# A change to a kernel

A Trainium2 kernel in raw Bass. Each change is traced through the code before it is run; then its result is given, and at the end why.

## The inputs

From the reference program:

~~~python
kernel_name = 'mk_hybrid_d1_jaxref_r8_28cec6'
~~~

The reference program's inputs, by name, type and shape:

~~~text
L0_attn_a_x: float32 [4, 512, 256]
L0_attn_a_w_y: float32 [256, 256]
L0_attn_a_b_y: float32 [256]
L0_attn_a_w_x: float32 [256, 256]
L0_attn_a_b_x: float32 [256]
L0_attn_a_conv_w: float32 [4, 256]
L0_attn_a_conv_b: float32 [256]
L0_attn_a_a_param: float32 [256]
L0_attn_a_w_ig: float32 [256, 256]
L0_attn_a_b_ig: float32 [256]
L0_attn_a_w_ag: float32 [256, 256]
L0_attn_a_b_ag: float32 [256]
L0_attn_a_w_out: float32 [256, 256]
L0_attn_a_b_out: float32 [256]
L0_attn_b_wq: float32 [256, 256]
L0_attn_b_wk: float32 [256, 256]
L0_attn_b_wv: float32 [256, 256]
L0_attn_b_tau: float32 [1]
L0_attn_b_nu: float32 [1]
L0_ffn_gate_w: float32 [16, 256]
L0_ffn_w1: float32 [16, 256, 176]
L0_ffn_w2: float32 [16, 176, 256]
L0_ffn_sw1: float32 [1, 256, 176]
L0_ffn_sw2: float32 [1, 176, 256]
~~~

## The kernel

This version passes the check below. Parts that the changes do not touch are left out, as marked.

~~~python
from contextlib import ExitStack
import concourse.bass as bass
import numpy as np
from concourse import mybir
ALU = mybir.AluOpType
ACT = mybir.ActivationFunctionType
F32 = mybir.dt.float32
F32R = mybir.dt.float32r
BF16 = mybir.dt.bfloat16
U32 = mybir.dt.uint32
I32 = mybir.dt.int32
AX_X = mybir.AxisListType.X
P = 128
B, T, D = 4, 512, 256
KD = D // P
TT = T // P
L = 256
TAPS = 4
E, H, TOPK = 16, 176, 2
G = 4
GS = E // G
NCH = -(-(E + 1) * H // P)
NROUTED = E * H // P
HID = NCH * P
assert E * H == NROUTED * P
HEADS, HD = 16, 16
HH = HEADS // 2
HP = HH // 2
HW = HH * HD
PAIR = 2
LN_EPS = 1e-5
L2_EPS = 1e-8
TOP_EPS = 1e-20
NEG = -1.0e30
NVEC = 10
(V_BY, V_BX, V_CB, V_AP, V_BIG, V_BAG, V_CW) = range(7)
MATS_A = 5
M_Y, M_X, M_IG, M_AG, M_OUT = range(MATS_A)
class Count:
    def __init__(self):
        self.n = {}
    def next(self, name, by=1):
        self.n[name] = self.n.get(name, 0) + by
        return self.n[name]
    def before(self, name):
        n = self.n.get(name, 0)
        self.n[name] = n + 1
        return n
def weave(main, n_main, side, n_side):
    done = 0
    for i in range(n_main):
        next(main)
        while done * n_main < (i + 1) * n_side:
            next(side)
            done += 1
    for rest in (main, side):
        assert next(rest, "end") == "end"
def run_all(steps):
    for _ in steps:
        pass
def hybrid_kernel(nc, x, mats_a, w_qkv, gate_w, w1, w2, vecs, b_out, tau, nu, sel, out):
    ctx = ExitStack()
    with ctx:
        def sb(name, shape, dt=F32, on=ctx):
            return on.enter_context(nc.sbuf_tensor(name, shape, dt))
        sems = []
        def sem(name):
            s = ctx.enter_context(nc.semaphore(name))
            sems.append(s)
            return s
        banks = [ctx.enter_context(nc.psum_tensor(f"bank{i}", [P, 512], F32)) for i in range(8)]
# ... lines 72 to 80 left out
        identb = sb("identb", [P, P], BF16)
        maskb = sb("maskb", [P, P], BF16)
        mv = sb("mv", [P, PAIR, TT, 2])
        stats = sb("stats", [P, TT, 6])
# ... lines 85 to 96 left out
        QA = B
        W1Q, W2Q = HID // QA, NCH // QA
        a_ctx = ExitStack()
        with a_ctx:
            def sba(name, shape, dt=F32):
                return sb(name, shape, dt, a_ctx)
# ... lines 103 to 204 left out
            CH = [(b, m) for b in range(PAIR) for m in range(2)]
# ... lines 206 to 297 left out
                        def link(ins):
                            ins.then_inc(a_self, 1)
                            dve.wait_ge(a_self, n.next("self"))
# ... lines 301 to 405 left out
        Z, CWB, ACC, SC, TP, OV = banks[0], banks[1], banks[2:4], banks[4:6], banks[6], banks[7]
        wqkv = [sb(f"wqkv{i}", [P, KD, 3 * D], F32R) for i in range(2)]
        xs = sb("xs", [P, PAIR, TT, D])
# ... lines 409 to 416 left out
        ov = big[:, 0:HW]
# ... lines 418 to 433 left out
        raw = sb("raw", [P, TT, 3 * HW])
        nrm = sb("nrm", [P, TT, 3 * HH])
        nrt = sb("nrt", [P, TT, 3 * HH])
        nry = sb("nry", [P, TT, 3 * HH])
        vt = raw[:, :, 2 * HW:]
        stq = sb("stq", [P, HH, 4, HD], F32R)
        stk = sb("stk", [P, HH, 4, HD], F32R)
        qT = sb("qT", [P, HP, T], F32R)
        kT = sb("kT", [P, HP, T], F32R)
        pr = sb("pr", [P, 2, T])
        sq = pr[:, :, 0:3 * HW]
        prT = sb("prT", [P, 2, T])
        nmax = sb("nmax", [P, 2])
        den = sb("den", [P, 2, HH])
        rden = sb("rden", [P, HH])
        UNITS = [(qt, h) for qt in range(TT) for h in range(HH)]
        NU = len(UNITS)
        N_EXPERTS = 3 * (NCH + 2)
        N_LN, N_ROUTE, N_FIN = 6, 8, 4
        N_PREP = 2 * TT + 6
        N_HALF = N_PREP + NU + 4
        X_EXPERTS, X_ATTENTION = 2, 2 * TT
        def evacuates(u):
            return "dve" if u % 3 == 2 else "act"
        c_qkv, c_hi, c_lo, c_pool = (sem(name) for name in ("c_qkv", "c_hi", "c_lo", "c_pool"))
        with nc.Block() as block:
            @block.gpsimd
            def _(pool):
                pool.memset(tri[:, :, :], 1.0).then_inc(c_pool, 1)
                pool.iota(iot[:, :], pattern=[[1, E]], base=0, channel_multiplier=0,
                          allow_small_or_imprecise_dtypes=True).then_inc(c_pool, 1)
                pool.wait_ge(c_pool, 2)
                pool.affine_select(out=tri[:, :, :], in_=tri[:, :, :], compare_op=ALU.is_gt, fill=0.0,
# ... lines 467 to 473 left out
            def _(act):
                for kk in range(KD):
                    act.wait_ge(c_qkv, 16 * (kk + 1))
                    act.activation(wqkv[0][:, kk, :], stage_q[:, kk, :], ACT.Copy).then_inc(c_hi, 1)
            @block.vector
            def _(dve):
                for kk in range(KD):
                    dve.wait_ge(c_hi, kk + 1)
                    dve.tensor_tensor(wqkv[1][:, kk, :], stage_q[:, kk, :], wqkv[0][:, kk, :].bitcast(F32),
                                      ALU.subtract).then_inc(c_lo, 1)
        clear()
        (x_in, x_out, self_dve, self_pool, ln_stats, rstd_ok, xn_ok, xt_ps, xt_hi, xt_lo, rt_ps,
         rt_exp, comb_ok, ct_ps, ct_ok, z_full, tanh_ok, z_used, c_full, t_ok, th_ok, tl_ok, o_done, acc_out,
         fin_ps, x_upd, qkv_ps, sq_ok, raw_ok, sq_used, st_ok, stT_ps, qkT_ok, sc_ps,
         max_ok, p_ok, pT_ps, pT_ok, pv_ps, ov_free) = (
            sem(name) for name in (
                "x_in", "x_out", "self_dve", "self_pool", "ln_stats", "rstd_ok", "xn_ok",
                "xt_ps", "xt_hi", "xt_lo", "rt_ps", "rt_exp", "comb_ok", "ct_ps", "ct_ok", "z_full", "tanh_ok",
                "z_used", "c_full", "t_ok", "th_ok", "tl_ok", "o_done", "acc_out", "fin_ps", "x_upd", "qkv_ps",
                "sq_ok", "raw_ok", "sq_used", "st_ok", "stT_ps", "qkT_ok", "sc_ps",
                "max_ok", "p_ok", "pT_ps", "pT_ok", "pv_ps", "ov_free"))
        def round_of_two(norm, route, experts, finish, half):
            def attention(b):
                yield from finish(b)
                yield from norm(b)
                yield from half(b, 0)
                yield from half(b, 1)
                yield from norm(b)
                yield from route(b)
            def norm_route(b):
                yield from norm(b)
                yield from route(b)
            n_attention = N_FIN + 2 * N_LN + 2 * N_HALF + N_ROUTE
            for _ in norm_route(0):
                pass
            weave(experts(0), N_EXPERTS, norm_route(1), N_LN + N_ROUTE)
            weave(experts(1), N_EXPERTS, attention(0), n_attention)
            weave(experts(0), N_EXPERTS, attention(1), n_attention)
            weave(experts(1), N_EXPERTS, finish(0), N_FIN)
            for _ in finish(1):
                pass
        with nc.Fori(0, B // PAIR) as it:
            with nc.Block() as block:
                @block.sync
                def _(sp):
# ... lines 519 to 521 left out
                    for b in range(PAIR):
                        sp.wait_ge(x_upd, PAIR * (X_EXPERTS + X_ATTENTION) + (b + 1) * X_EXPERTS)
                        sp.dma_start(out_rows[bass.ds(it * PAIR + b, 1), :, :, :].rearrange("o p t d -> (o p) t d"),
                                     xs[:, b, :, :]).then_inc(x_out, 16)
                    sp.wait_ge(x_out, 16 * PAIR)
                @block.tensor
                def _(pe):
# ... lines 529 to 533 left out
                    def norm(b):
                        for _ in range(3):
                            yield
                        pe.wait_ge(xn_ok, n.next("xn", TT))
                        for kk in range(KD):
                            for t in range(TT):
                                last = pe.transpose(SC[kk][:, t * P:(t + 1) * P], xn[:, t, kk * P:(kk + 1) * P], ident[:, :])
                            last.then_inc(xt_ps, 1)
                            yield
                        pe.wait_ge(xt_lo, n.next("xt_lo", KD))
                        yield
                    def route(b):
                        for t in range(TT):
                            tok = slice(t * P, (t + 1) * P)
                            for kk in range(KD):
                                last = split_product(TP[:, t * E:(t + 1) * E], (xTh[b][:, kk, tok], xTl[b][:, kk, tok]),
                                                     (gw[0][:, kk, :], gw[1][:, kk, :]), kk == 0, kk == KD - 1)
                        last.then_inc(rt_ps, 1)
                        for _ in range(N_ROUTE - 2):
                            yield
                        pe.wait_ge(comb_ok, n.next("comb"))
                        for t in range(TT):
                            last = pe.transpose(TP[0:2 * E, t * P:(t + 1) * P], cc[:, t, :].bitcast(F32), ident[:, :])
                        last.then_inc(ct_ps, 1)
                        yield
                        yield
                    def experts(b):
                        pe.wait_ge(ct_ok, n.next("ct"))
                        inst = n.before("experts")
                        for c in range(NCH + 2):
                            g = inst * NCH + c
                            if c < NCH:
                                hid = slice(c * P, (c + 1) * P)
                                if g:
                                    pe.wait_ge(z_used, g)
                                for kk in range(KD):
                                    last = split_product(Z[:, :], (w1h[:, kk, hid], w1l[:, kk, hid]),
                                                         (xTh[b][:, kk, :], xTl[b][:, kk, :]), kk == 0, kk == KD - 1)
                                last.then_inc(z_full, 1)
                            if c < NROUTED:
                                if g:
                                    pe.wait_ge(t_ok, g)
                                pe.matmul(CWB[:, :], selr[:, c * P:(c + 1) * P], cT[b][:, :], start=True, stop=True).then_inc(c_full, 1)
                            yield
                            if c >= 2:
                                if c == 2 and inst:
                                    pe.wait_ge(acc_out, KD * inst)
                                pe.wait_ge(tl_ok, g - 1)
                            for m in range(KD):
                                if c >= 2:
                                    k = g % 2
                                    last = split_product(ACC[m][:, :], (w2h[:, c - 2, m * P:(m + 1) * P], w2l[:, c - 2, m * P:(m + 1) * P]),
                                                         (tvh[:, k, :], tvl[:, k, :]), c == 2, c == NCH + 1)
                                    if m == KD - 1:
                                        last.then_inc(o_done, 1)
                                yield
                    def finish(b):
                        yield
                        pe.wait_ge(acc_out, n.next("acc", KD))
                        for j in range(2):
                            for t in range(2):
                                for kk in range(KD):
                                    last = pe.transpose(SC[j][:, t * D + kk * P:t * D + (kk + 1) * P],
                                                        yT[:, kk, (2 * j + t) * P:(2 * j + t + 1) * P], ident[:, :])
                            last.then_inc(fin_ps, 1)
                            yield
                        yield
                    def half(b, hf):
                        cols = slice(hf * 3 * HW, (hf + 1) * 3 * HW)
                        for i in range(N_PREP):
                            if i < TT:
                                t = i
                                if t >= 2:
                                    pe.wait_ge(raw_ok, n.n.get("raw", 0) + t - 1)
                                tok = slice(t * P, (t + 1) * P)
                                for kk in range(KD):
                                    last = split_product(SC[t % 2][:, 0:3 * HW], (xTh[b][:, kk, tok], xTl[b][:, kk, tok]),
                                                         (wqkv[0][:, kk, cols], wqkv[1][:, kk, cols]), kk == 0, kk == KD - 1)
                                last.then_inc(qkv_ps, 1)
                            if i == TT:
                                n.next("raw", TT)
                            if i >= TT + 6:
                                t = i - TT - 6
                                pe.wait_ge(st_ok, n.next("st", 2))
                                k = n.n.get("qkT", 0) + 2 * t
                                if k:
                                    pe.wait_ge(qkT_ok, k)
                                for bank, st in ((TP, stq), (OV, stk)):
                                    rows = st[:, :, :, :].bitcast(F32).rearrange("p (j h) f d -> p j (h f d)", h=2)
                                    if bank is OV and t == 0 and n.n.get("ov", 0):
                                        pe.wait_ge(ov_free, n.n["ov"])
                                    for j in range(HP):
                                        last = pe.transpose(bank[:, j * P:(j + 1) * P], rows[:, j, :], ident[:, :])
                                    last.then_inc(stT_ps, 1)
                            yield
                        pe.wait_ge(qkT_ok, n.next("qkT", 2 * TT))
                        for u in range(NU + 4):
                            if 3 <= u < NU + 3:
                                pe.wait_ge(pT_ok, n.next("pT"))
                            if 2 <= u < NU + 2:
                                qt, h = UNITS[u - 2]
                                pe.wait_ge(p_ok, n.next("p"))
                                for j in range(qt + 1):
                                    last = pe.transpose(TP[:, j * P:(j + 1) * P], pr[:, u % 2, j * P:(j + 1) * P], ident[:, :])
                                last.then_inc(pT_ps, 1)
                            if u < NU:
                                qt, h = UNITS[u]
                                w = (qt + 1) * P
                                r = slice((h % 2) * 64, (h % 2) * 64 + 64)
                                pe.matmul(SC[u % 2][:, 0:w], qT[r, h // 2, qt * P:(qt + 1) * P], kT[r, h // 2, 0:w],
                                          start=True, stop=False)
                                pe.matmul(SC[u % 2][:, w - P:w], identb[:, :], maskb[:, :], start=False, stop=True).then_inc(sc_ps, 1)
                            if 3 <= u < NU + 3:
                                qt, h = UNITS[u - 3]
                                if h == 0 and n.before("ov"):
                                    pe.wait_ge(ov_free, n.n["ov"] - 1)
                                for j in range(qt + 1):
                                    last = pe.matmul(OV[:, h * HD:(h + 1) * HD], prT[:, (u - 3) % 2, j * P:(j + 1) * P],
                                                     vt[:, j, h * HD:(h + 1) * HD], start=(j == 0), stop=(j == qt))
                                last.then_inc(pv_ps, 1)
                            yield
                    round_of_two(norm, route, experts, finish, half)
                @block.scalar
                def _(act):
                    n = Count()
                    def norm(b):
                        for _ in range(3):
                            yield
                        for kk in range(KD):
                            act.wait_ge(xt_ps, n.next("xt"))
                            act.activation(xTh[b][:, kk, :], SC[kk][:, :], ACT.Copy).then_inc(xt_hi, 1)
                            yield
                        yield
                    def route(b):
                        act.wait_ge(rt_ps, n.next("rt"))
                        act.activation(score[:, :, :, :].rearrange("p t g e -> p (t g e)"), TP[:, 0:TT * E], ACT.Exp,
                                       scale=-1.0).then_inc(rt_exp, 1)
                        for _ in range(N_ROUTE - 2):
                            yield
                        act.wait_ge(ct_ps, n.next("ct"))
                        act.activation(cT[b][:, :], TP[0:2 * E, :], ACT.Copy).then_inc(ct_ok, 1)
                        yield
                        yield
                    def experts(b):
                        inst = n.before("experts")
                        for c in range(NCH + 2):
                            g = inst * NCH + c
                            if 1 <= c <= NCH:
                                act.wait_ge(t_ok, g)
                                if g >= 3:
                                    act.wait_ge(o_done, g - 2)
                                act.activation(tvh[:, (g - 1) % 2, :], tv[:, (g - 1) % 2, :], ACT.Copy).then_inc(th_ok, 1)
                            yield
                            if c < NCH:
                                act.wait_ge(z_full, g + 1)
                                act.activation(th[:, g % 2, :], Z[:, :], ACT.Tanh, scale=0.5).then_inc(tanh_ok, 1)
                            yield
                            yield
                    def finish(b):
                        act.wait_ge(o_done, n.next("fin", NCH))
                        act.activation(yT[:, 0, :], ACC[0][:, :], ACT.Copy).then_inc(acc_out, 1)
                        for _ in range(N_FIN):
                            yield
                    def half(b, hf):
                        for i in range(N_PREP):
                            if 1 <= i <= TT:
                                t = i - 1
                                act.wait_ge(qkv_ps, n.next("qkv"))
                                g = n.before("sq")
                                if g >= 2:
                                    act.wait_ge(sq_used, g - 1)
                                act.activation(sq[:, t % 2, :], SC[t % 2][:, 0:3 * HW], ACT.Square).then_inc(sq_ok, 1)
                                act.activation(raw[:, t, :], SC[t % 2][:, 0:3 * HW], ACT.Copy).then_inc(raw_ok, 1)
                            if i >= TT + 6:
                                t = i - TT - 6
                                for bank, dst in ((TP, qT), (OV, kT)):
                                    act.wait_ge(stT_ps, n.next("stT"))
                                    act.activation(dst[:, :, t * P:(t + 1) * P],
                                                   bank[:, :].rearrange("p (j q) -> p j q", j=HP), ACT.Copy).then_inc(qkT_ok, 1)
                            yield
                        for u in range(NU + 4):
                            if 2 <= u < NU + 2:
                                qt, h = UNITS[u - 2]
                                k = n.next("pT")
                                if evacuates(u - 2) == "act":
                                    act.wait_ge(pT_ps, k)
                                    act.activation(prT[:, u % 2, 0:(qt + 1) * P], TP[:, 0:(qt + 1) * P], ACT.Copy).then_inc(pT_ok, 1)
                            if 1 <= u <= NU:
                                qt, h = UNITS[u - 1]
                                w, k = (qt + 1) * P, (u - 1) % 2
                                act.wait_ge(max_ok, n.next("max"))
                                act.activation(pr[:, k, 0:w], SC[k][:, 0:w], ACT.Exp, bias=nmax[:, k:k + 1],
                                               accum_out=den[:, qt % 2, h:h + 1]).then_inc(p_ok, 1)
                            yield
                    round_of_two(norm, route, experts, finish, half)
                @block.gpsimd
                def _(pool):
                    n = Count()
                    def norm(b):
                        pool.wait_ge(ln_stats, n.next("ln", TT))
                        pool.tensor_scalar(vare[:, :], mv[:, 0, :, 1], LN_EPS, None, ALU.add).then_inc(self_pool, 1)
                        pool.wait_ge(self_pool, n.next("self"))
                        pool.tensor_tensor(rstd[:, 0, :], vare[:, :], mhalf[:, :], ALU.pow).then_inc(rstd_ok, 1)
                        for _ in range(N_LN):
                            yield
                    def route(b):
                        for _ in range(N_ROUTE):
                            yield
                    def experts(b):
                        for _ in range(N_EXPERTS):
                            yield
                    def finish(b):
                        for _ in range(N_FIN):
                            yield
                    def half(b, hf):
                        for _ in range(N_HALF):
                            yield
                    round_of_two(norm, route, experts, finish, half)
                @block.vector
                def _(dve):
                    n = Count()
                    def link(ins):
                        ins.then_inc(self_dve, 1)
                        dve.wait_ge(self_dve, n.next("self"))
                    def norm(b):
                        if n.n.get("upd", 0):
                            dve.wait_ge(x_upd, n.n["upd"])
                        else:
                            dve.wait_ge(x_in, 16 * PAIR)
                        for t in range(TT):
                            link(dve.bn_stats(stats[:, t, :], xs[:, b, t, :]))
                            dve.bn_aggr(mv[:, 0, t, :], stats[:, t, :]).then_inc(ln_stats, 1)
                        yield
                        dve.wait_ge(rstd_ok, n.next("rstd"))
                        for t in range(TT):
                            dve.tensor_scalar(xn[:, t, :], xs[:, b, t, :], mv[:, 0, t, 0:1], rstd[:, 0, t:t + 1],
                                              ALU.subtract, ALU.mult).then_inc(xn_ok, 1)
                        yield
                        yield
                        for kk in range(KD):
                            dve.wait_ge(xt_hi, n.next("xt"))
                            dve.tensor_tensor(xTl[b][:, kk, :], SC[kk][:, :], xTh[b][:, kk, :].bitcast(F32),
                                              ALU.subtract).then_inc(xt_lo, 1)
                            yield
                        yield
                    def route(b):
                        flat = score[:, :, :, :].rearrange("p t g e -> p (t g e)")
                        dve.wait_ge(rt_exp, n.next("rt"))
                        link(dve.tensor_scalar(flat, flat, 1.0, None, ALU.add))
                        link(dve.reciprocal(flat, flat))
                        dve.tensor_tensor(pmx[:, :, :, :], score[:, :, :, 0:2], score[:, :, :, 2:4], ALU.max)
                        link(dve.tensor_tensor(pmn[:, :, :, :], score[:, :, :, 0:2], score[:, :, :, 2:4], ALU.min))
                        dve.tensor_tensor(gsum[:, :, :], pmx[:, :, :, 0], pmx[:, :, :, 1], ALU.max)
                        dve.tensor_tensor(gbest[:, :, :], pmx[:, :, :, 0], pmx[:, :, :, 1], ALU.min)
                        link(dve.tensor_tensor(pmn[:, :, :, 0], pmn[:, :, :, 0], pmn[:, :, :, 1], ALU.max))
                        link(dve.tensor_tensor(gbest[:, :, :], gbest[:, :, :], pmn[:, :, :, 0], ALU.max))
                        link(dve.tensor_tensor(gsum[:, :, :], gsum[:, :, :], gbest[:, :, :], ALU.add))
                        yield
                        shape = [P, TT, G, G]
                        other = gsum[:, :, :].unsqueeze(2).broadcast_to(shape)
                        own = gsum[:, :, :].unsqueeze(3).broadcast_to(shape)
                        dve.tensor_tensor(gcmp[:, :, :, :], other, own, ALU.is_gt)
                        link(dve.tensor_tensor(gcm2[:, :, :, :], other, own, ALU.is_ge))
                        link(dve.tensor_tensor(gcm2[:, :, :, :], gcm2[:, :, :, :],
                                               tri[:, :, :].unsqueeze(1).broadcast_to(shape), ALU.mult))
                        link(dve.tensor_tensor(gcmp[:, :, :, :], gcmp[:, :, :, :], gcm2[:, :, :, :], ALU.max))
                        link(dve.tensor_reduce(gbest[:, :, :], gcmp[:, :, :, :], AX_X, ALU.add))
                        link(dve.tensor_scalar(gbest[:, :, :], gbest[:, :, :], 2.0, None, ALU.is_lt))
                        link(dve.tensor_tensor(score[:, :, :, :], score[:, :, :, :],
                                               gbest[:, :, :].unsqueeze(3).broadcast_to([P, TT, G, GS]), ALU.mult))
                        yield
                        rows = score[:, :, :, :].rearrange("p t g e -> p t (g e)")
                        for t in range(TT):
                            link(dve.max(top8[:, t, :], rows[:, t, :]))
                        for t in range(TT):
                            last = dve.max_index(idx8[:, t, :], top8[:, t, :], rows[:, t, :])
                            if t == TT - 1:
                                link(last)
                        yield
                        dve.tensor_copy(idxf[:, :, :], idx8[:, :, 0:TOPK])
                        link(dve.tensor_tensor(wsum[:, :], top8[:, :, 0], top8[:, :, 1], ALU.add))
                        link(dve.tensor_scalar(wsum[:, :], wsum[:, :], TOP_EPS, None, ALU.add))
                        link(dve.reciprocal(wsum[:, :], wsum[:, :]))
                        link(dve.scalar_tensor_tensor(out=wtop[:, :, :], in0=top8[:, :, 0:TOPK], scalar=0.5,
                                                      in1=wsum[:, :].unsqueeze(2).broadcast_to([P, TT, TOPK]),
                                                      op0=ALU.mult, op1=ALU.mult))
                        yield
                        wide = [P, TT, E]
                        for j, c in enumerate((cw, cw2)):
                            link(dve.tensor_tensor(c[:, :, :], iot[:, :].unsqueeze(1).broadcast_to(wide),
                                                   idxf[:, :, j:j + 1].broadcast_to(wide), ALU.is_equal))
                            link(dve.tensor_tensor(c[:, :, :], c[:, :, :], wtop[:, :, j:j + 1].broadcast_to(wide), ALU.mult))
                        link(dve.tensor_tensor(cw[:, :, :], cw[:, :, :], cw2[:, :, :], ALU.add))
                        link(dve.tensor_copy(cc[:, :, 0:E], cw[:, :, :]))
                        dve.tensor_tensor(cc[:, :, E:2 * E], cw[:, :, :], cc[:, :, 0:E].bitcast(F32), ALU.subtract).then_inc(comb_ok, 1)
                        for _ in range(N_ROUTE - 4):
                            yield
                    def experts(b):
                        inst = n.before("experts")
                        for c in range(NCH + 2):
                            g = inst * NCH + c
                            k = g % 2
                            yield
                            if 1 <= c <= NCH:
                                dve.wait_ge(th_ok, g)
                                dve.tensor_tensor(tvl[:, 1 - k, :], tv[:, 1 - k, :], tvh[:, 1 - k, :].bitcast(F32),
                                                  ALU.subtract).then_inc(tl_ok, 1)
                            if c < NCH:
                                dve.wait_ge(tanh_ok, g + 1)
                                dve.scalar_tensor_tensor(out=th[:, k, :], in0=th[:, k, :], scalar=1.0, in1=Z[:, :],
                                                         op0=ALU.add, op1=ALU.mult).then_inc(z_used, 1)
                            yield
                            if c < NCH:
                                dve.wait_ge(z_used, g + 1)
                                if c < NROUTED:
                                    dve.wait_ge(c_full, n.next("c"))
                                    dve.tensor_tensor(tv[:, k, :], th[:, k, :], CWB[:, :], ALU.mult).then_inc(t_ok, 1)
                                else:
                                    dve.tensor_scalar(tv[:, k, :], th[:, k, :], 0.5, None, ALU.mult).then_inc(t_ok, 1)
                            yield
                    def finish(b):
                        dve.wait_ge(o_done, n.next("fin", NCH))
                        dve.tensor_copy(yT[:, 1, :], ACC[1][:, :]).then_inc(acc_out, 1)
                        yield
                        for j in range(2):
                            dve.wait_ge(fin_ps, n.next("fin_ps"))
                            rows = xs[:, b, 2 * j:2 * j + 2, :].rearrange("p t d -> p (t d)")
                            dve.tensor_tensor(rows, SC[j][:, :], rows, ALU.add).then_inc(x_upd, 1)
                            n.next("upd")
                            yield
                        yield
                    def half(b, hf):
                        def heads(ap):
                            return ap.rearrange("p (h d) -> p h d", d=HD)
                        def stack(t):
                            dve.wait_ge(raw_ok, n.n["raw"])
                            link(dve.tensor_tensor(heads(raw[:, t, :]), heads(raw[:, t, :]),
                                                   nrt[:, t, :].unsqueeze(2).broadcast_to([P, 3 * HH, HD]), ALU.mult))
                            k = n.n.get("stT", 0) + 2 * t
                            if k:
                                dve.wait_ge(stT_ps, k)
                            for st, first, step, c in ((stq, (0, 1), 2, 0), (stk, (0, 2), 1, HW)):
                                both = heads(raw[:, t, c:c + HW]).unsqueeze(2).broadcast_to([P, HH, 2, HD])
                                hi = st[:, :, first[0]:first[0] + step + 1:step, :]
                                lo = st[:, :, first[1]:first[1] + step + 1:step, :]
                                link(dve.tensor_copy(hi, both))
                                dve.tensor_tensor(lo, both, hi.bitcast(F32), ALU.subtract).then_inc(st_ok, 1)
                        n.next("raw", TT)
                        for step in range(N_PREP):
                            i = step - 1
                            if 0 <= i < TT:
                                dve.wait_ge(sq_ok, n.next("sq"))
                                dve.tensor_reduce(nrm[:, i, :], heads(sq[:, i % 2, :]), AX_X, ALU.add).then_inc(sq_used, 1)
                                dve.wait_ge(sq_used, n.next("sq_used"))
                                if i == TT - 1:
# ... lines 889 to 901 left out
                                    link(dve.reciprocal(nrt[:, :, :], nrt[:, :, :]))
                                    link(dve.tensor_scalar(nrt[:, :, 0:HH], nrt[:, :, 0:HH], taub[:, 0:1], None, ALU.mult))
                            if TT + 4 <= i < 2 * TT + 4:
                                stack(i - TT - 4)
                            yield
                        n.next("stT", 2 * TT)
                        for u in range(NU + 4):
                            if 1 <= u <= NU:
                                qt, h = UNITS[u - 1]
                                k = (u - 1) % 2
                                dve.wait_ge(sc_ps, n.next("sc"))
                                dve.tensor_reduce(nmax[:, k:k + 1], SC[k][:, 0:(qt + 1) * P], AX_X, ALU.max,
                                                  negate=True).then_inc(max_ok, 1)
                            if 2 <= u < NU + 2:
                                qt, h = UNITS[u - 2]
                                k = n.next("pT")
                                if evacuates(u - 2) == "dve":
                                    dve.wait_ge(pT_ps, k)
                                    dve.tensor_copy(prT[:, u % 2, 0:(qt + 1) * P], TP[:, 0:(qt + 1) * P]).then_inc(pT_ok, 1)
                            if u >= 3 and u < NU + 3 and UNITS[u - 3][1] == HH - 1:
                                qt = UNITS[u - 3][0]
                                dve.wait_ge(p_ok, n.n.get("pv", 0) + u - 2)
                                link(dve.reciprocal(rden[:, :], den[:, qt % 2, :]))
                                link(dve.tensor_scalar(rden[:, :], rden[:, :], nub[:, 0:1], None, ALU.mult))
                                dve.wait_ge(pv_ps, n.n.get("pv", 0) + u - 2)
                                dve.tensor_tensor(heads(ov[:, :]), heads(OV[:, 0:HW]),
                                                  rden[:, :].unsqueeze(2).broadcast_to([P, HH, HD]), ALU.mult).then_inc(ov_free, 1)
                                dve.wait_ge(ov_free, n.next("ov"))
                                rows = xs[:, b, qt, hf * HW:(hf + 1) * HW]
                                dve.tensor_tensor(rows, rows, ov[:, :], ALU.add).then_inc(x_upd, 1)
                                n.next("upd")
                            yield
# ... lines 934 to 936 left out
def kernel(**inputs):
# ... lines 938 to 950 left out
    rows = [a[pre + k] for k in ("b_y", "b_x", "conv_b", "a_param", "b_ig", "b_ag")] + list(a[pre + "conv_w"])
    vecs = np.stack(rows).reshape(NVEC, 2, P).transpose(2, 0, 1).reshape(P, NVEC * 2)
    sel = np.tile(np.repeat(np.eye(E, dtype=np.float32), H, axis=1), (2, 1))
# ... lines 954 to 959 left out
    args = [nc.dram_tensor(k, v.shape, mybir.dt.from_np(v.dtype), kind="ExternalInput").ap() for k, v in arrays.items()]
    out = nc.dram_tensor("out", (B, T, D), F32, kind="ExternalOutput").ap()
# ... lines 962 to 965 left out
~~~

## The check

Each version is built for the chip and then run in the instruction-level simulator with its race detector on. The run must end, and the outputs must be finite and agree with the reference within bounds. A version can fail by a data race, a semaphore race, a deadlock, NaN or inf, wrong values, a read of memory that it has not written, or a refusal by the build. The simulator fills memory that was never written with NaN and refuses most reads of bytes that still belong to an earlier tile.

## Change 1, to the kernel above

~~~diff
--- before.py
+++ after.py
@@ -46,18 +46,16 @@
         n = self.n.get(name, 0)
         self.n[name] = n + 1
         return n
-def weave(main, n_main, side, n_side):
-    done = 0
-    for i in range(n_main):
-        next(main)
-        while done * n_main < (i + 1) * n_side:
-            next(side)
+def weave(main, n_main, side, weights):
+    done, due = 0, 0.0
+    for w in weights:
+        next(side)
+        due += w
+        while done < round(due / sum(weights) * n_main):
+            next(main)
             done += 1
     for rest in (main, side):
         assert next(rest, "end") == "end"
-def run_all(steps):
-    for _ in steps:
-        pass
 def hybrid_kernel(nc, x, mats_a, w_qkv, gate_w, w1, w2, vecs, b_out, tau, nu, sel, out):
     ctx = ExitStack()
     with ctx:
@@ -436,25 +434,30 @@
         nrt = sb("nrt", [P, TT, 3 * HH])
         nry = sb("nry", [P, TT, 3 * HH])
         vt = raw[:, :, 2 * HW:]
-        stq = sb("stq", [P, HH, 4, HD], F32R)
-        stk = sb("stk", [P, HH, 4, HD], F32R)
+        st0 = sb("st0", [P, 2, HH, 4, HD], F32R)
         qT = sb("qT", [P, HP, T], F32R)
         kT = sb("kT", [P, HP, T], F32R)
         pr = sb("pr", [P, 2, T])
         sq = pr[:, :, 0:3 * HW]
         prT = sb("prT", [P, 2, T])
-        nmax = sb("nmax", [P, 2])
+        stacks = [[buf[:, i, :].rearrange("p (h f d) -> p h f d", h=HH, f=4) for i in range(2)]
+                  for buf in (st0[:, :, :, :, :].rearrange("p i h f d -> p i (h f d)"), prT[:, :, :].bitcast(F32R))]
+        HI_OF, LO_OF = (slice(0, 3, 2), slice(0, 2)), (slice(1, 4, 2), slice(2, 4))
+        nmax = sb("nmax", [P, 2, TT])
         den = sb("den", [P, 2, HH])
         rden = sb("rden", [P, HH])
-        UNITS = [(qt, h) for qt in range(TT) for h in range(HH)]
+        UNITS = [(qt, h, max(1, TT // (qt + 1))) for qt in range(TT) for h in range(0, HH, max(1, TT // (qt + 1)))]
         NU = len(UNITS)
         N_EXPERTS = 3 * (NCH + 2)
-        N_LN, N_ROUTE, N_FIN = 6, 8, 4
-        N_PREP = 2 * TT + 6
-        N_HALF = N_PREP + NU + 4
+        W_NORM = [3.0, 2.5, 1.0, 0.7, 1.5, 0.0]
+        W_ROUTE = [2.0, 2.0, 2.0, 2.0, 2.0, 1.0, 1.0, 0.0]
+        W_FIN = [2.0, 1.0, 1.0, 1.0]
+        W_PREP = [0.3] * TT + [1.0] * (TT + 7)
+        W_UNITS = [1.0] * 3 + [0.3] * (NU - 3) + [0.8] * 4
+        N_NORM, N_ROUTE, N_FIN, N_PREP, N_UNITS = (len(w) for w in (W_NORM, W_ROUTE, W_FIN, W_PREP, W_UNITS))
         X_EXPERTS, X_ATTENTION = 2, 2 * TT
         def evacuates(u):
-            return "dve" if u % 3 == 2 else "act"
+            return "dve" if u % 2 else "act"
         c_qkv, c_hi, c_lo, c_pool = (sem(name) for name in ("c_qkv", "c_hi", "c_lo", "c_pool"))
         with nc.Block() as block:
             @block.gpsimd
@@ -485,13 +488,13 @@
         (x_in, x_out, self_dve, self_pool, ln_stats, rstd_ok, xn_ok, xt_ps, xt_hi, xt_lo, rt_ps,
          rt_exp, comb_ok, ct_ps, ct_ok, z_full, tanh_ok, z_used, c_full, t_ok, th_ok, tl_ok, o_done, acc_out,
          fin_ps, x_upd, qkv_ps, sq_ok, raw_ok, sq_used, st_ok, stT_ps, qkT_ok, sc_ps,
-         max_ok, p_ok, pT_ps, pT_ok, pv_ps, ov_free) = (
+         max_ok, p_ok, mul_ok, sthi_ok, pT_ps, pT_ok, pv_ps, ov_free) = (
             sem(name) for name in (
                 "x_in", "x_out", "self_dve", "self_pool", "ln_stats", "rstd_ok", "xn_ok",
                 "xt_ps", "xt_hi", "xt_lo", "rt_ps", "rt_exp", "comb_ok", "ct_ps", "ct_ok", "z_full", "tanh_ok",
                 "z_used", "c_full", "t_ok", "th_ok", "tl_ok", "o_done", "acc_out", "fin_ps", "x_upd", "qkv_ps",
                 "sq_ok", "raw_ok", "sq_used", "st_ok", "stT_ps", "qkT_ok", "sc_ps",
-                "max_ok", "p_ok", "pT_ps", "pT_ok", "pv_ps", "ov_free"))
+                "max_ok", "p_ok", "mul_ok", "sthi_ok", "pT_ps", "pT_ok", "pv_ps", "ov_free"))
         def round_of_two(norm, route, experts, finish, half):
             def attention(b):
                 yield from finish(b)
@@ -503,13 +506,13 @@
             def norm_route(b):
                 yield from norm(b)
                 yield from route(b)
-            n_attention = N_FIN + 2 * N_LN + 2 * N_HALF + N_ROUTE
+            w_attention = W_FIN + 2 * (W_NORM + W_PREP + W_UNITS) + W_ROUTE
             for _ in norm_route(0):
                 pass
-            weave(experts(0), N_EXPERTS, norm_route(1), N_LN + N_ROUTE)
-            weave(experts(1), N_EXPERTS, attention(0), n_attention)
-            weave(experts(0), N_EXPERTS, attention(1), n_attention)
-            weave(experts(1), N_EXPERTS, finish(0), N_FIN)
+            weave(experts(0), N_EXPERTS, norm_route(1), W_NORM + W_ROUTE)
+            weave(experts(1), N_EXPERTS, attention(0), w_attention)
+            weave(experts(0), N_EXPERTS, attention(1), w_attention)
+            weave(experts(1), N_EXPERTS, finish(0), W_FIN)
             for _ in finish(1):
                 pass
         with nc.Fori(0, B // PAIR) as it:
@@ -612,14 +615,14 @@
                                 last.then_inc(qkv_ps, 1)
                             if i == TT:
                                 n.next("raw", TT)
-                            if i >= TT + 6:
-                                t = i - TT - 6
+                            if i >= TT + 7:
+                                t = i - TT - 7
                                 pe.wait_ge(st_ok, n.next("st", 2))
                                 k = n.n.get("qkT", 0) + 2 * t
                                 if k:
                                     pe.wait_ge(qkT_ok, k)
-                                for bank, st in ((TP, stq), (OV, stk)):
-                                    rows = st[:, :, :, :].bitcast(F32).rearrange("p (j h) f d -> p j (h f d)", h=2)
+                                for bank, st in zip((TP, OV), stacks[t % 2]):
+                                    rows = st.bitcast(F32).rearrange("p (j h) f d -> p j (h f d)", h=2)
                                     if bank is OV and t == 0 and n.n.get("ov", 0):
                                         pe.wait_ge(ov_free, n.n["ov"])
                                     for j in range(HP):
@@ -631,25 +634,31 @@
                             if 3 <= u < NU + 3:
                                 pe.wait_ge(pT_ok, n.next("pT"))
                             if 2 <= u < NU + 2:
-                                qt, h = UNITS[u - 2]
+                                qt, h, nh = UNITS[u - 2]
                                 pe.wait_ge(p_ok, n.next("p"))
-                                for j in range(qt + 1):
+                                for j in range(nh * (qt + 1)):
                                     last = pe.transpose(TP[:, j * P:(j + 1) * P], pr[:, u % 2, j * P:(j + 1) * P], ident[:, :])
                                 last.then_inc(pT_ps, 1)
                             if u < NU:
-                                qt, h = UNITS[u]
+                                qt, h0, nh = UNITS[u]
                                 w = (qt + 1) * P
-                                r = slice((h % 2) * 64, (h % 2) * 64 + 64)
-                                pe.matmul(SC[u % 2][:, 0:w], qT[r, h // 2, qt * P:(qt + 1) * P], kT[r, h // 2, 0:w],
-                                          start=True, stop=False)
-                                pe.matmul(SC[u % 2][:, w - P:w], identb[:, :], maskb[:, :], start=False, stop=True).then_inc(sc_ps, 1)
+                                for j in range(nh):
+                                    h = h0 + j
+                                    r = slice((h % 2) * 64, (h % 2) * 64 + 64)
+                                    pe.matmul(SC[u % 2][:, j * w:(j + 1) * w], qT[r, h // 2, qt * P:(qt + 1) * P],
+                                              kT[r, h // 2, 0:w], start=True, stop=False)
+                                    last = pe.matmul(SC[u % 2][:, (j + 1) * w - P:(j + 1) * w], identb[:, :], maskb[:, :],
+                                                     start=False, stop=True)
+                                last.then_inc(sc_ps, 1)
                             if 3 <= u < NU + 3:
-                                qt, h = UNITS[u - 3]
-                                if h == 0 and n.before("ov"):
+                                qt, h0, nh = UNITS[u - 3]
+                                if h0 == 0 and n.before("ov"):
                                     pe.wait_ge(ov_free, n.n["ov"] - 1)
-                                for j in range(qt + 1):
-                                    last = pe.matmul(OV[:, h * HD:(h + 1) * HD], prT[:, (u - 3) % 2, j * P:(j + 1) * P],
-                                                     vt[:, j, h * HD:(h + 1) * HD], start=(j == 0), stop=(j == qt))
+                                for h in range(h0, h0 + nh):
+                                    for j in range(qt + 1):
+                                        block = (h - h0) * (qt + 1) + j
+                                        last = pe.matmul(OV[:, h * HD:(h + 1) * HD], prT[:, (u - 3) % 2, block * P:(block + 1) * P],
+                                                         vt[:, j, h * HD:(h + 1) * HD], start=(j == 0), stop=(j == qt))
                                 last.then_inc(pv_ps, 1)
                             yield
                     round_of_two(norm, route, experts, finish, half)
@@ -704,26 +713,40 @@
                                     act.wait_ge(sq_used, g - 1)
                                 act.activation(sq[:, t % 2, :], SC[t % 2][:, 0:3 * HW], ACT.Square).then_inc(sq_ok, 1)
                                 act.activation(raw[:, t, :], SC[t % 2][:, 0:3 * HW], ACT.Copy).then_inc(raw_ok, 1)
-                            if i >= TT + 6:
-                                t = i - TT - 6
+                            if i >= TT + 7:
+                                t = i - TT - 7
                                 for bank, dst in ((TP, qT), (OV, kT)):
                                     act.wait_ge(stT_ps, n.next("stT"))
                                     act.activation(dst[:, :, t * P:(t + 1) * P],
                                                    bank[:, :].rearrange("p (j q) -> p j q", j=HP), ACT.Copy).then_inc(qkT_ok, 1)
-                            yield
+                            if TT + 5 <= i < 2 * TT + 5:
+                                t = i - TT - 5
+                                k = n.n.get("st_free", 0) + 2 * (t - 1)
+                                if k > 0:
+                                    act.wait_ge(stT_ps, k)
+                                act.wait_ge(mul_ok, n.next("mul"))
+                                for j in range(2):
+                                    part = raw[:, t, j * HW:(j + 1) * HW].rearrange("p (h d) -> p h d", d=HD)
+                                    act.activation(stacks[t % 2][j][:, :, HI_OF[j], :], part.unsqueeze(2).broadcast_to([P, HH, 2, HD]),
+                                                   ACT.Copy).then_inc(sthi_ok, 1)
+                            yield
+                        n.next("st_free", 2 * TT)
                         for u in range(NU + 4):
                             if 2 <= u < NU + 2:
-                                qt, h = UNITS[u - 2]
+                                qt, h, nh = UNITS[u - 2]
+                                w = nh * (qt + 1) * P
                                 k = n.next("pT")
                                 if evacuates(u - 2) == "act":
                                     act.wait_ge(pT_ps, k)
-                                    act.activation(prT[:, u % 2, 0:(qt + 1) * P], TP[:, 0:(qt + 1) * P], ACT.Copy).then_inc(pT_ok, 1)
+                                    act.activation(prT[:, u % 2, 0:w], TP[:, 0:w], ACT.Copy).then_inc(pT_ok, 1)
                             if 1 <= u <= NU:
-                                qt, h = UNITS[u - 1]
+                                qt, h, nh = UNITS[u - 1]
                                 w, k = (qt + 1) * P, (u - 1) % 2
                                 act.wait_ge(max_ok, n.next("max"))
-                                act.activation(pr[:, k, 0:w], SC[k][:, 0:w], ACT.Exp, bias=nmax[:, k:k + 1],
-                                               accum_out=den[:, qt % 2, h:h + 1]).then_inc(p_ok, 1)
+                                for j in range(nh):
+                                    last = act.activation(pr[:, k, j * w:(j + 1) * w], SC[k][:, j * w:(j + 1) * w], ACT.Exp,
+                                                          bias=nmax[:, k, j:j + 1], accum_out=den[:, qt % 2, h + j:h + j + 1])
+                                last.then_inc(p_ok, 1)
                             yield
                     round_of_two(norm, route, experts, finish, half)
                 @block.gpsimd
@@ -734,7 +757,7 @@
                         pool.tensor_scalar(vare[:, :], mv[:, 0, :, 1], LN_EPS, None, ALU.add).then_inc(self_pool, 1)
                         pool.wait_ge(self_pool, n.next("self"))
                         pool.tensor_tensor(rstd[:, 0, :], vare[:, :], mhalf[:, :], ALU.pow).then_inc(rstd_ok, 1)
-                        for _ in range(N_LN):
+                        for _ in range(N_NORM):
                             yield
                     def route(b):
                         for _ in range(N_ROUTE):
@@ -746,7 +769,7 @@
                         for _ in range(N_FIN):
                             yield
                     def half(b, hf):
-                        for _ in range(N_HALF):
+                        for _ in range(N_PREP + N_UNITS):
                             yield
                     round_of_two(norm, route, experts, finish, half)
                 @block.vector
@@ -761,7 +784,9 @@
                         else:
                             dve.wait_ge(x_in, 16 * PAIR)
                         for t in range(TT):
-                            link(dve.bn_stats(stats[:, t, :], xs[:, b, t, :]))
+                            last = dve.bn_stats(stats[:, t, :], xs[:, b, t, :])
+                        link(last)
+                        for t in range(TT):
                             dve.bn_aggr(mv[:, 0, t, :], stats[:, t, :]).then_inc(ln_stats, 1)
                         yield
                         dve.wait_ge(rstd_ok, n.next("rstd"))
@@ -865,19 +890,6 @@
                     def half(b, hf):
                         def heads(ap):
                             return ap.rearrange("p (h d) -> p h d", d=HD)
-                        def stack(t):
-                            dve.wait_ge(raw_ok, n.n["raw"])
-                            link(dve.tensor_tensor(heads(raw[:, t, :]), heads(raw[:, t, :]),
-                                                   nrt[:, t, :].unsqueeze(2).broadcast_to([P, 3 * HH, HD]), ALU.mult))
-                            k = n.n.get("stT", 0) + 2 * t
-                            if k:
-                                dve.wait_ge(stT_ps, k)
-                            for st, first, step, c in ((stq, (0, 1), 2, 0), (stk, (0, 2), 1, HW)):
-                                both = heads(raw[:, t, c:c + HW]).unsqueeze(2).broadcast_to([P, HH, 2, HD])
-                                hi = st[:, :, first[0]:first[0] + step + 1:step, :]
-                                lo = st[:, :, first[1]:first[1] + step + 1:step, :]
-                                link(dve.tensor_copy(hi, both))
-                                dve.tensor_tensor(lo, both, hi.bitcast(F32), ALU.subtract).then_inc(st_ok, 1)
                         n.next("raw", TT)
                         for step in range(N_PREP):
                             i = step - 1
@@ -902,23 +914,34 @@
                                     link(dve.reciprocal(nrt[:, :, :], nrt[:, :, :]))
                                     link(dve.tensor_scalar(nrt[:, :, 0:HH], nrt[:, :, 0:HH], taub[:, 0:1], None, ALU.mult))
                             if TT + 4 <= i < 2 * TT + 4:
-                                stack(i - TT - 4)
-                            yield
-                        n.next("stT", 2 * TT)
+                                t = i - TT - 4
+                                dve.wait_ge(raw_ok, n.n["raw"])
+                                dve.tensor_tensor(heads(raw[:, t, :]), heads(raw[:, t, :]),
+                                                  nrt[:, t, :].unsqueeze(2).broadcast_to([P, 3 * HH, HD]), ALU.mult).then_inc(mul_ok, 1)
+                            if TT + 5 <= i < 2 * TT + 5:
+                                t = i - TT - 5
+                                for j in range(2):
+                                    dve.wait_ge(sthi_ok, n.next("sthi"))
+                                    st = stacks[t % 2][j]
+                                    both = heads(raw[:, t, j * HW:(j + 1) * HW]).unsqueeze(2).broadcast_to([P, HH, 2, HD])
+                                    dve.tensor_tensor(st[:, :, LO_OF[j], :], both, st[:, :, HI_OF[j], :].bitcast(F32),
+                                                      ALU.subtract).then_inc(st_ok, 1)
+                            yield
                         for u in range(NU + 4):
                             if 1 <= u <= NU:
-                                qt, h = UNITS[u - 1]
+                                qt, h, nh = UNITS[u - 1]
                                 k = (u - 1) % 2
                                 dve.wait_ge(sc_ps, n.next("sc"))
-                                dve.tensor_reduce(nmax[:, k:k + 1], SC[k][:, 0:(qt + 1) * P], AX_X, ALU.max,
-                                                  negate=True).then_inc(max_ok, 1)
+                                dve.tensor_reduce(nmax[:, k, 0:nh], SC[k][:, 0:nh * (qt + 1) * P].rearrange("p (h w) -> p h w", h=nh),
+                                                  AX_X, ALU.max, negate=True).then_inc(max_ok, 1)
                             if 2 <= u < NU + 2:
-                                qt, h = UNITS[u - 2]
+                                qt, h, nh = UNITS[u - 2]
+                                w = nh * (qt + 1) * P
                                 k = n.next("pT")
                                 if evacuates(u - 2) == "dve":
                                     dve.wait_ge(pT_ps, k)
-                                    dve.tensor_copy(prT[:, u % 2, 0:(qt + 1) * P], TP[:, 0:(qt + 1) * P]).then_inc(pT_ok, 1)
-                            if u >= 3 and u < NU + 3 and UNITS[u - 3][1] == HH - 1:
+                                    dve.tensor_copy(prT[:, u % 2, 0:w], TP[:, 0:w]).then_inc(pT_ok, 1)
+                            if 3 <= u < NU + 3 and UNITS[u - 3][1] + UNITS[u - 3][2] == HH:
                                 qt = UNITS[u - 3][0]
                                 dve.wait_ge(p_ok, n.n.get("pv", 0) + u - 2)
                                 link(dve.reciprocal(rden[:, :], den[:, qt % 2, :]))
~~~

### Trace

1. The diff in order.
 - `weave` takes a weight list, advances the side first, and `run_all` goes.
 - `stq`/`stk` become `st0` [P,2,8,4,16] plus a view of `prT` (`stacks`).
 - `nmax` becomes [P,2,4].
 - `UNITS` groups heads, weights replace counts, and `evacuates` goes by parity.
 - `mul_ok` and `sthi_ok` are added.
 - PE: stack transposes one step later, grouped scores, transposes and PV in SC, TP and OV.
 - ACT: writes the hi stacks, with a grouped evacuation and Exp.
 - Pool: yield counts only.
 - DVE: one link for four `bn_stats`, `stack` split into a multiply step and a lo step, grouped max and copy.

2. Do the generators end together? The units are qt0: h 0,4 (nh 4); qt1: h 0,2,4,6 (nh 2); qt2 and qt3: eight each (4//3=1, 4//4=1). NU=2+4+8+8=22. `W_UNITS` has 3+19+4=26 entries = NU+4. `W_PREP` has 4+11=15. Norm yields 3+2+1=6, equal to `W_NORM`. Route yields 6+2=8 on PE and 4+4=8 on DVE. Finish yields 4. Pool's half yields 15+26. In `weave` the last `due / sum(weights) * n_main` is n_main up to float noise, and `round` removes the noise. The asserts hold, and every engine computes the same interleaving.

3. Can side-first order deadlock? In `weave(experts(1), ..., attention(0), ...)` side step 0 is `finish(0)`: ACT and DVE wait `o_done` at NCH, whose matmuls were all issued in the previous weave. They raise `acc_out`. PE of instance 1 waits `acc_out` at 2 only at c=2. Each step needs earlier steps or an acyclic part of its own step, so the new ratio adds no cycle.

4. Prep pipeline, t=0. DVE multiplies at i=8 (step 9) and raises `mul_ok` to 1. ACT at i=9 waits 1 and writes q hi and k hi, `sthi_ok` 2. DVE at i=9 (step 10) first issues the multiply for t=1, then waits `sthi_ok` 1 and 2 and raises `st_ok` to 2. PE at i=11 waits `st_ok` 2 and raises `stT_ps` to 2; ACT at i=11 evacuates. Middle, t=2: DVE multiplies at step 11; ACT at i=11 evacuates t=0, waits `stT_ps` at k=2 and `mul_ok` 3, then writes hi. Last, t=3: multiply i=11, hi i=12, lo i=12 (step 13), transpose i=14, inside 15. PE at i=12 waits `qkT_ok` 2, raised by ACT at i=11. No cycle appears.

5. Is a stack buffer reused too early? t=2 rewrites `stacks[0]`; k=2 covers both t=0 transposes. t=3 waits 4, covering t=1. In the second half `st_free`=8: t=0 waits 6 (old t=2), t=1 waits 8 (old t=3), t=2 waits 10. DVE's lo follows ACT through `sthi_ok`, so the same wait protects it.

6. `stacks[1]` is `prT`. Does ACT's hi write for t=1 hit bytes the previous half's PV still reads? DVE's last unit (u=24, `UNITS[21]` = (3,7,1), 7+1=HH) waits `pv_ps` up to its 22nd unit before its later multiply. `mul_ok` carries that to ACT, closing it. In the other direction, ACT writes `prT` slot 0 at u=2 after `pT_ps`, raised behind the t=3 stack transposes in PE order; DVE's slot 1 write waits `pT_ps` too. The TensorE page of the Trainium skill has matmuls starting and completing in program order.

7. Layout: 8*4*16=512 = T, so the `prT` view fits exactly. `HI_OF[0]` gives 0,2 and `LO_OF[0]` 1,3; for k hi is 0,1 and lo 2,3. These equal the removed slices. The lo operand reads the F32R-rounded hi through `bitcast(F32)`, so the split stays exact as before. ACT's broadcast source and strided destination are both [P,8,2,16].

8. Who orders `raw`? DVE multiplies in place, ACT reads after `mul_ok`, and DVE rereads after `sthi_ok`, which ACT raised after that. PE reads `vt` after `st_ok`. The next half's `raw` write by ACT waits `qkv_ps`, behind the PV matmuls. `nrt` was finished by a `link`.

9. Grouped scores: the widths are 4*128, 2*256, 384 and 512, each within one bank of 512 fp32. Unit 0: head 0 starts on columns 0:128, the mask adds there, then head 1 starts on 128:256. A start clears bits over the whole bank and not data; head 0's group is already complete, so nothing is lost. Each mask matmul follows its own head's start and finds its bits set. The mask block ends at (j+1)*w, the diagonal block of that head.

10. Row tiles: head 0 uses rows 0:64 and head 1 rows 64:128, now in the same bank. The PSUM page warns about two writes from different row tiles of one tiling mode. Between them stands the 128-row `identb`/`maskb` matmul, which occupies all rows, so the two 64-row tiles are never adjacent. The direction full array then half array into one bank is new; the Trainium skill does not say that this pair collides. A small doubt stays.

11. Slots in the unit loop. At PE step u: wait `pT_ok` for unit u-3, wait `p_ok` for u-2, transpose u-2 into TP, score u, PV u-3. SC[u%2] is rewritten after `p_ok` of u-2, raised on the last Exp; ScalarE is strict FIFO by the skill. `pr` slot of unit v is rewritten after `max_ok`, which follows `sc_ps`, issued behind the transposes of v-2. `prT` slot of v follows `pT_ps` of v, behind PV of v-2. `nmax` slot k is likewise behind `p_ok` of v-2. Index check for qt1: head j, block b is j*2+b in `pr`, TP and `prT`, matching `block`.

12. Could two engines' increments of `pT_ok` meet one wait? PE waits for unit u-3's evacuation before it transposes u-2, and the next evacuator waits that `pT_ps`. Only one increment is outstanding, so parity routing adds no semaphore race.

13. Maximum and sums: the input [P,nh,w] reduces over X to [P,nh], fitting `nmax[:, k, 0:nh]` (nh at most 4). Bias `nmax[:, k, j:j+1]` and `den[..., h+j]` are [P,1]. For qt0 DVE reads `den` at u=4 after `p_ok` 2; slot 0 is rewritten by unit 6 at step 7, after DVE's own later reduce. For OV, qt1 starts at u=5 behind `ov_free` 1, raised by DVE at u=4 from `pv_ps` 2. PV groups run one head at a time. Output updates stay four per half, so `X_ATTENTION` holds.

14. Four `bn_stats` then `link(last)`: the wait covers the last; VectorE's queue is strict FIFO, so the earlier three finish before it. `route` relies on the same shape with `pmx` and `pmn`. No stale read.

15. Space: `st0` is 4096 bytes, replacing two buffers of 2048; `nmax` grows 24 bytes. The local name `block` in PE's `half` shadows nothing that function uses.

16. Hidden places: whether left-out lines call `run_all`, the old `weave` or `N_LN`, and how the `pv` counter advances, is not visible (half and the early phases are partly left out).

17. No fault was followed to an end. The riskiest new access is ACT's write of hi stacks into `prT`, closed by `act.wait_ge(mul_ok, n.next("mul"))` behind DVE's `pv_ps` wait. The remaining doubts are the row-tile mix of step 10 and the hidden lines. The forecast is a pass.

Verdict before the run: it passes the check (chance of passing: 85 in 100).

### Result

The version failed with a data race.

~~~text
PsumBankConflict: PSUM bank conflict (core 0): PE WRITE(bank4) and the earlier PE WRITE(bank4) both use PSUM bank 4, partitions 0-31, and nothing orders them: the earlier instruction is PE instruction #867 and engine PE is only synchronized with PE instructions through #866. PSUM collision: two Tensor Engine matmuls from different row tiles (stationary operands at SBUF partitions 0 and 64, tiling mode 64x128) write the same PSUM bank quadrant (partitions 0-127 and 0-127) without ordering. The PE array runs different row tiles of one tiling mode concurrently; on trn2 this is NRT error 1004 (PSUM_COLLISION) at 4 or more fp32 columns per matmul and silently wrong sums at 1-2 columns.
Prior Instruction I-1557 :  PE Matmult wait:S[qkT_ok]>=8 out=[dt.float32@bank4_set:[[512, 128], [1, 128]]] in=[dt.float32r@kT_set:[[2048, 64], [1, 128]], dt.float32r@qT_set:[[2048, 64], [1, 128]]] start_tensor_calc=True stop_tensor_calc=False tile_size=(64, 128) tile_position=(0, 0) 
Current Instruction I-1559 :  PE Matmult out=[dt.float32@bank4_set+128:[[512, 128], [1, 128]]] in=[dt.float32r@kT_set+131072:[[2048, 64], [1, 128]], dt.float32r@qT_set+131072:[[2048, 64], [1, 128]]] start_tensor_calc=True stop_tensor_calc=False tile_size=(64, 128) tile_position=(64, 0) 
~~~

## Trying a fix

Step 10 doubted this place but let it pass. PE #867 (I-1557), head 0's score, has its operands at partition 0; I-1559, head 1's, has them at partition 64. In unit 0 both write bank4, `SC[0]`, at columns 0:128 and 128:256, in mode 64x128. The new `for j in range(nh):` puts both row tiles in one bank; the old loop put one head in each. The `identb` matmul between them, I-1558, is only queue order: PE is synchronized through #866. A repair must make PE wait for one head's completion before the next head writes. A counter raised by each non-final mask matmul covers the score before it and keeps the grouping. Every unit with nh above 1 is covered; later units reusing a bank already wait `p_ok`.

~~~diff
--- before.py
+++ after.py
@@ -489,5 +489,5 @@
          rt_exp, comb_ok, ct_ps, ct_ok, z_full, tanh_ok, z_used, c_full, t_ok, th_ok, tl_ok, o_done, acc_out,
          fin_ps, x_upd, qkv_ps, sq_ok, raw_ok, sq_used, st_ok, stT_ps, qkT_ok, sc_ps,
-         max_ok, p_ok, mul_ok, sthi_ok, pT_ps, pT_ok, pv_ps, ov_free) = (
+         max_ok, p_ok, mul_ok, sthi_ok, pT_ps, pT_ok, pv_ps, ov_free, head_ok) = (
             sem(name) for name in (
                 "x_in", "x_out", "self_dve", "self_pool", "ln_stats", "rstd_ok", "xn_ok",
@@ -495,5 +495,5 @@
                 "z_used", "c_full", "t_ok", "th_ok", "tl_ok", "o_done", "acc_out", "fin_ps", "x_upd", "qkv_ps",
                 "sq_ok", "raw_ok", "sq_used", "st_ok", "stT_ps", "qkT_ok", "sc_ps",
-                "max_ok", "p_ok", "mul_ok", "sthi_ok", "pT_ps", "pT_ok", "pv_ps", "ov_free"))
+                "max_ok", "p_ok", "mul_ok", "sthi_ok", "pT_ps", "pT_ok", "pv_ps", "ov_free", "head_ok"))
         def round_of_two(norm, route, experts, finish, half):
             def attention(b):
@@ -644,4 +644,6 @@
                                 w = (qt + 1) * P
                                 for j in range(nh):
+                                    if j:
+                                        pe.wait_ge(head_ok, n.next("head"))
                                     h = h0 + j
                                     r = slice((h % 2) * 64, (h % 2) * 64 + 64)
@@ -650,4 +652,6 @@
                                     last = pe.matmul(SC[u % 2][:, (j + 1) * w - P:(j + 1) * w], identb[:, :], maskb[:, :],
                                                      start=False, stop=True)
+                                    if j < nh - 1:
+                                        last.then_inc(head_ok, 1)
                                 last.then_inc(sc_ps, 1)
                             if 3 <= u < NU + 3:
~~~

Each unit raises `head_ok` nh-1 times and waits as often, so the counts agree and every wait follows its own increment in PE order. Each half adds 2*3 + 4*1 = 10 increments. The final mask still raises only `sc_ps`. The new semaphore must be cleared between rounds; that likely happens through `sems`, whose use is on left-out lines. A later fault hidden by this one remains possible, but the stack, slot and counter chains recount cleanly. Chance of passing: 84 in 100.

The patched version passed the check.

The run confirms that a counted wait between heads removes the race with the grouping kept; the patched version was not run on a chip. The patch cures the fault: `head_ok` counts the completion of the mask matmul behind each earlier score. It gives up any overlap of neighbouring heads' matmuls inside a unit. A wait is not the only possible repair, as the text before the run had it: a unit could group heads of one parity only, or give each parity its own bank, so that no bank meets two row tiles inside a unit. That `sems` clears the new semaphore was a guess at left-out lines, and was marked as likely.

## Why change 1 failed

The deciding rule is on the PSUM page of the Trainium skill: row tiles of one tiling mode need software ordering before they write one bank and quadrant, and disjoint columns do not help. Before the change a unit held one head, and units alternated banks with h % 2 = u % 2, so each bank saw one parity, and its reuse waited on `p_ok`. The page measured error 1004 for such pairs at four or more columns. Whether the full-row mask matmul separates them on a chip was not run.

The trace in hindsight. Step 10 met the exact place and closed it with "so the two 64-row tiles are never adjacent". It assumed, without checking, that a full-array matmul between two row tiles orders them, and kept only "a small doubt". The printed loop showed the gap before the run: `h = h0 + j`, the slice by `h % 2`, one `SC[u % 2]`, and no wait inside `for j in range(nh)`.

Step 9 checked the widths, the written bits and the mask columns for these heads, which are separate questions from the collision. The other counts recheck: 22 units, 26 and 15 weights, `st_free` waits of 6, 8 and 10, and 24 bytes for `nmax`.

To carry over. When several small-K matmuls of one tiling mode write the same PSUM bank and quadrant, list the row tile of each and require either one row tile for all or a real wait or an explicit drain between different ones. Disjoint columns, or a full-array matmul in between, are not a wait.
